# Four graph neural network layers over a dense adjacency matrix

A Trainium2 kernel in Tile, and a series of changes to it. Each change is traced through the code, then its result is given.

The kernel runs four layers in turn over 3,327 nodes padded to 26 blocks of 128, with layers 0 to 2 walking four column chunks of 832 and layer 3 walking node groups of six or seven blocks. TensorE accumulates each chunk's neighbour sums in PSUM over the 26 blocks; VectorE, ScalarE and GpSimd do the elementwise work, and each group's epilogue applies weights, residual and layer norm. Layer 1 is the heaviest: `pair_norms`, `pair_factors` and `aggregate` turn each block and chunk into weights, in a staggered loop that keeps three pairs of blocks in flight. Layer 2 also stores in `rank` a bounded neighbour position, which layer 3 turns into bf16 powers of two, or zero, for its matmuls. All ordering comes from tracked reads and writes of tiles and from pool slots that are released after a tile's last access.

## The inputs

The reference program's inputs, by name, type and shape:

~~~text
x: float32 [3327, 64]
adj: float32 [3327, 3327]
L0_gnn_W: float32 [64, 128]
L1_gnn_weight: float32 [64, 64]
L1_gnn_bias: float32 [64]
L2_gnn_W: float32 [128, 64]
L2_gnn_b: float32 [64]
L3_gnn_weight: float32 [64, 64]
L3_gnn_bias: float32 [64]
~~~

## The kernel

This version passes the check below.

~~~python
from contextlib import ExitStack
import concourse.bass as bass
import concourse.tile as tile
from concourse import mybir
from concourse._compat import with_exitstack
from concourse.masks import make_identity
FP = mybir.dt.float32
BF = mybir.dt.bfloat16
I32 = mybir.dt.int32
U16 = mybir.dt.uint16
U8 = mybir.dt.uint8
AF = mybir.ActivationFunctionType
ALU = mybir.AluOpType
AX = mybir.AxisListType
PSUM = bass.MemoryType.PSUM
N = 3327
P = 128
NB = 26
NP = NB * P
D = 64
CH = 832
HC = CH // 2
NCH = NP // CH
GROUPS = [(0, 6), (6, 13), (13, 19), (19, 26)]
GB = 7
LN_EPS = 1e-5
MIN_NORM = 1e-15
TANH_CLIP = 1.0 - 1e-5
N0 = 0.25
C1, C2, C3 = 0.666678, 0.39892487, 0.31451103
LN_SHIFT = 40
RSQRT_MAGIC = 1597463007.0
MAX_NEIGH = 100
@with_exitstack
def four_gnn_layers_kernel(
    ctx: ExitStack,
    tc: tile.TileContext,
    x: bass.AP,
    xt: bass.AP,
    adjt: bass.AP,
    w0t: bass.AP,
    w1: bass.AP,
    b1: bass.AP,
    w2: bass.AP,
    b2: bass.AP,
    w3: bass.AP,
    b3: bass.AP,
    out: bass.AP,
):
    nc = tc.nc
    const = ctx.enter_context(tc.tile_pool(name="const", bufs=1))
    nodes = ctx.enter_context(tc.tile_pool(name="nodes", bufs=1))
    small = ctx.enter_context(tc.tile_pool(name="small", bufs=2))
    adjp = ctx.enter_context(tc.tile_pool(name="adjp", bufs=3))
    wa0 = const.tile([D, D], FP, name="wa0")
    nc.scalar.dma_start(out=wa0, in_=w0t[0:D, :])
    wb0 = const.tile([D + 1, D + 1], FP, name="wb0")
    nc.gpsimd.memset(wb0, 0.0)
    nc.gpsimd.memset(wb0[D : D + 1, D : D + 1], 1.0)
    nc.scalar.dma_start(out=wb0[0:D, 0:D], in_=w0t[D : 2 * D, :])
    w1s = const.tile([D, D], FP, name="w1s")
    nc.scalar.dma_start(out=w1s, in_=w1)
    wa2 = const.tile([D, D], FP, name="wa2")
    nc.scalar.dma_start(out=wa2, in_=w2[0:D, :])
    wb2 = const.tile([D, D], FP, name="wb2")
    nc.scalar.dma_start(out=wb2, in_=w2[D : 2 * D, :])
    w3s = const.tile([D, D], FP, name="w3s")
    nc.scalar.dma_start(out=w3s, in_=w3)
    bias = {}
    for name, src in (("b1", b1), ("b2", b2), ("b3", b3)):
        bias[name] = const.tile([P, 1, D], FP, name=f"bias_{name}")
        nc.scalar.dma_start(out=bias[name][:, 0, :], in_=src.partition_broadcast(P))
    ident = const.tile([P, P], FP, name="ident")
    make_identity(nc, ident)
    exp_bias = const.tile([P, 1], FP, name="exp_bias")
    nc.gpsimd.memset(exp_bias, 0.5 * LN_SHIFT * 0.6931471805599453)
    tri = const.tile([P, P], BF, name="tri")
    nc.gpsimd.memset(tri, -1.0)
    nc.gpsimd.affine_select(
        out=tri, in_=tri, compare_op=ALU.is_gt, fill=0.0, base=0,
        pattern=[[-1, P]], channel_multiplier=1,
    )
    nc.gpsimd.affine_select(
        out=tri, in_=tri, compare_op=ALU.not_equal, fill=float(MAX_NEIGH), base=0,
        pattern=[[-1, P]], channel_multiplier=1,
    )
    minus = const.tile([P, P], BF, name="minus")
    nc.gpsimd.memset(minus, -1.0)
    deg = const.tile([P, NB], FP, name="deg")
    def load_adj(c, jb):
        t = adjp.tile([P, CH], FP, name="adj", tag="adj")
        nc.sync.dma_start(out=t, in_=adjt[c, jb])
        return t
    def col(t, nb):
        return t[:, 0:nb].unsqueeze(2).to_broadcast([P, nb, D])
    def rsqrt(v, nb):
        y = small.tile([P, GB], FP, name="rs_y", tag="rs_y")
        h = small.tile([P, GB], FP, name="rs_h", tag="rs_h")
        y, h, v = y[:, 0:nb], h[:, 0:nb], v[:, 0:nb]
        nc.vector.tensor_scalar(
            y.bitcast(I32), v.bitcast(I32), -0.5, RSQRT_MAGIC, op0=ALU.mult, op1=ALU.add
        )
        for _ in range(4):
            nc.vector.tensor_mul(h, v, y)
            nc.vector.tensor_mul(h, h, y)
            nc.vector.tensor_scalar(h, h, -0.5, 1.5, op0=ALU.mult, op1=ALU.add)
            nc.vector.tensor_mul(y, y, h)
        return y
    def layernorm(y, nb, dst):
        m = small.tile([P, GB], FP, name="ln_m", tag="ln_m")
        nc.vector.tensor_reduce(m[:, 0:nb], y, axis=AX.X, op=ALU.add)
        nc.vector.tensor_scalar(m[:, 0:nb], m[:, 0:nb], 1.0 / D, None, op0=ALU.mult)
        nc.vector.tensor_tensor(y, y, col(m, nb), op=ALU.subtract)
        sq = small.tile([P, GB, D], FP, name="sq", tag="sq")
        nc.scalar.activation(sq[:, 0:nb, :], y, AF.Square)
        v = small.tile([P, GB], FP, name="ln_v", tag="ln_v")
        nc.vector.tensor_reduce(v[:, 0:nb], sq[:, 0:nb, :], axis=AX.X, op=ALU.add)
        nc.vector.tensor_scalar(
            v[:, 0:nb], v[:, 0:nb], 1.0 / D, LN_EPS, op0=ALU.mult, op1=ALU.add
        )
        r = rsqrt(v, nb)
        nc.vector.tensor_tensor(dst, y, col(r, nb), op=ALU.mult)
    def sum_of_squares(v, nb, floor):
        sq = small.tile([P, GB, D], FP, name="sq", tag="sq")
        nc.scalar.activation(sq[:, 0:nb, :], v, AF.Square)
        s = small.tile([P, GB], FP, name="ss", tag="ss")
        nc.vector.tensor_reduce(s[:, 0:nb], sq[:, 0:nb, :], axis=AX.X, op=ALU.add)
        nc.vector.tensor_scalar_max(s[:, 0:nb], s[:, 0:nb], floor)
        return s
    def halves(t):
        return t.rearrange("p (h c) -> p h c", h=2)
    x1 = nodes.tile([P, NB, D + 2], FP, name="x1")
    x2 = nodes.tile([P, NB, D], FP, name="x2")
    feat1 = ctx.enter_context(tc.tile_pool(name="feat1", bufs=1))
    pair = ctx.enter_context(ExitStack())
    pairp = pair.enter_context(tc.tile_pool(name="pairp", bufs=1))
    rhs1 = pairp.tile([D + 2, NP], FP, name="rhs1")
    lden = pairp.tile([D + 2, NP], FP, name="lden")
    ld2 = pairp.tile([D + 2, NP], FP, name="ld2")
    with tc.tile_pool(name="l0", bufs=1) as l0, tc.tile_pool(
        name="l0acc", bufs=2, space=PSUM
    ) as accp, tc.tile_pool(name="l0ep", bufs=4, space=PSUM) as epp, tc.tile_pool(
        name="l0y", bufs=2
    ) as yp:
        x0 = nodes.tile([P, NB, D + 1], FP, name="x0")
        nc.scalar.dma_start(out=x0[:, :, 0:D], in_=x.rearrange("(c p) d -> p c d", p=P))
        nc.gpsimd.memset(x0[:, :, D : D + 1], 1.0)
        x0t = l0.tile([D, NP], FP, name="x0t")
        nc.scalar.dma_start(out=x0t, in_=xt)
        neigh = l0.tile([D + 1, NP], FP, name="neigh0")
        def epilogue0(b0, b1_):
            nb = b1_ - b0
            pa = epp.tile([P, 512], FP, name="pa", tag="ep")
            pb = epp.tile([P, 512], FP, name="pb", tag="ep")
            pa = pa[:, 0 : nb * D].rearrange("p (b f) -> p b f", f=D)
            pb = pb[:, 0 : nb * (D + 1)].rearrange("p (b f) -> p b f", f=D + 1)
            for k in range(nb):
                cols = bass.ts(b0 + k, P)
                nc.tensor.matmul(pa[:, k, :], lhsT=x0t[:, cols], rhs=wa0, start=True, stop=True)
                nc.tensor.matmul(pb[:, k, :], lhsT=neigh[:, cols], rhs=wb0, start=True, stop=True)
            nc.vector.tensor_copy(deg[:, b0:b1_], pb[:, :, D])
            rd = small.tile([P, GB], FP, name="rd", tag="rd")
            nc.vector.tensor_scalar_add(rd[:, 0:nb], deg[:, b0:b1_], 1.0)
            nc.vector.reciprocal(rd[:, 0:nb], rd[:, 0:nb])
            y = yp.tile([P, GB, D], FP, name="y0", tag="y")[:, 0:nb, :]
            nc.vector.tensor_tensor(y, pb[:, :, 0:D], col(rd, nb), op=ALU.mult)
            nc.vector.tensor_add(y, y, pa)
            nc.vector.tensor_add(y, y, x0[:, b0:b1_, 0:D])
            layernorm(y, nb, x1[:, b0:b1_, 0:D])
            sq = small.tile([P, GB, D], FP, name="sq", tag="sq")
            nc.scalar.activation(sq[:, 0:nb, :], x1[:, b0:b1_, 0:D], AF.Square)
            s = small.tile([P, GB], FP, name="ss", tag="ss")
            nc.vector.tensor_reduce(s[:, 0:nb], sq[:, 0:nb, :], axis=AX.X, op=ALU.add)
            nc.vector.memset(x1[:, b0:b1_, D : D + 1], 1.0)
            nc.vector.tensor_copy(x1[:, b0:b1_, D + 1], s[:, 0:nb])
            xb = yp.tile([P, GB, D + 2], FP, name="xb", tag="xb")
            nc.gpsimd.tensor_copy(xb[:, 0:nb, 0:D], x1[:, b0:b1_, 0:D])
            nc.gpsimd.tensor_copy(xb[:, 0:nb, D], s[:, 0:nb])
            nc.gpsimd.memset(xb[:, 0:nb, D + 1 : D + 2], 1.0)
            for k0 in range(0, nb, 4):
                kn = min(4, nb - k0)
                cols = bass.ds((b0 + k0) * P, kn * P)
                t1 = epp.tile([P, 512], FP, name="t1", tag="ep")
                t2 = epp.tile([P, 512], FP, name="t2", tag="ep")
                for k in range(kn):
                    nc.tensor.transpose(t1[0 : D + 2, bass.ts(k, P)], x1[:, b0 + k0 + k, :], ident)
                    nc.tensor.transpose(t2[0 : D + 2, bass.ts(k, P)], xb[:, k0 + k, :], ident)
                w = kn * P
                nc.vector.tensor_copy(rhs1[:, cols], t1[0 : D + 2, 0:w])
                nc.scalar.mul(lden[0:D, cols], t1[0:D, 0:w], -2.0)
                nc.scalar.copy(lden[D : D + 2, cols], t1[D : D + 2, 0:w])
                nc.scalar.mul(ld2[0:D, cols], t2[0:D, 0:w], -2.0)
                nc.scalar.copy(ld2[D : D + 2, cols], t2[D : D + 2, 0:w])
        for c in range(NCH):
            acc = accp.tile([P, 2, 512], FP, name="acc0", tag="acc")
            for jb in range(NB):
                a = load_adj(c, jb)
                for h in range(2):
                    nc.tensor.matmul(
                        acc[0 : D + 1, h, 0:HC], lhsT=x0[:, jb, :], rhs=a[:, bass.ts(h, HC)],
                        start=(jb == 0), stop=(jb == NB - 1),
                    )
            nc.scalar.copy(halves(neigh[:, bass.ts(c, CH)]), acc[0 : D + 1, :, 0:HC])
            epilogue0(*GROUPS[c])
    x2t = feat1.tile([D, NP], FP, name="x2t")
    with tc.tile_pool(name="l1", bufs=1) as l1, tc.tile_pool(
        name="l1w", bufs=2
    ) as wp, tc.tile_pool(name="l1y", bufs=1) as yp, tc.tile_pool(
        name="l1pair", bufs=2, space=PSUM
    ) as pp, tc.tile_pool(name="l1acc", bufs=1, space=PSUM) as accp, tc.tile_pool(
        name="l1ep", bufs=2, space=PSUM
    ) as epp:
        sums = l1.tile([D + 2, NP], FP, name="sums1")
        def pair_norms(c, jb):
            den = wp.tile([P, CH], FP, name="den", tag="den", bufs=6)
            d2 = wp.tile([P, CH], FP, name="d2", tag="d2", bufs=4)
            for h in range(2):
                cols = bass.ds(c * CH + h * HC, HC)
                pd = pp.tile([P, 512], FP, name="pd", tag="pd")
                pn = pp.tile([P, 512], FP, name="pn", tag="pn")
                nc.tensor.matmul(
                    pd[:, 0:HC], lhsT=lden[:, bass.ts(jb, P)], rhs=rhs1[:, cols], start=True, stop=True
                )
                nc.tensor.matmul(
                    pn[:, 0:HC], lhsT=ld2[:, bass.ts(jb, P)], rhs=rhs1[:, cols], start=True, stop=True
                )
                nc.vector.tensor_scalar_max(den[:, bass.ts(h, HC)], pd[:, 0:HC], MIN_NORM)
                nc.vector.tensor_scalar_max(d2[:, bass.ts(h, HC)], pn[:, 0:HC], 1e-16)
            p = wp.tile([P, CH], FP, name="p", tag="p", bufs=6)
            nc.gpsimd.tensor_mul(p, d2, den)
            q = wp.tile([P, CH], FP, name="q", tag="q", bufs=6)
            nc.scalar.activation(q, p, AF.Ln, scale=float(2.0**LN_SHIFT))
            return den, d2, p, q
        def pair_factors(den, d2, p, q):
            nc.scalar.activation(q, q, AF.Exp, bias=exp_bias, scale=-0.5)
            t = wp.tile([P, CH], FP, name="t", tag="t", bufs=3)
            nc.scalar.activation(t, q, AF.Square)
            nc.vector.tensor_mul(t, t, p)
            nc.vector.scalar_tensor_tensor(q, t, -3.0, q, op0=ALU.add, op1=ALU.mult)
            nc.vector.scalar_tensor_tensor(d2, d2, -0.5, q, op0=ALU.mult, op1=ALU.mult)
            nc.vector.tensor_scalar_min(den, d2, TANH_CLIP)
            return den, q, p, t
        def aggregate(jb, n, q, p, t, a, acc):
            nc.scalar.activation(p, n, AF.Ln, bias=1.0, scale=1.0)
            nc.scalar.activation(t, n, AF.Ln, bias=1.0, scale=-1.0)
            nc.gpsimd.tensor_sub(p, p, t)
            z = wp.tile([P, CH], FP, name="z", tag="z")
            nc.scalar.activation(z, n, AF.Square)
            s = wp.tile([P, CH], FP, name="s", tag="s")
            nc.scalar.activation(s, z, AF.Copy, bias=C2, scale=C3)
            nc.gpsimd.tensor_mul(s, s, z)
            nc.vector.scalar_tensor_tensor(s, s, C1, z, op0=ALU.add, op1=ALU.mult)
            nc.vector.scalar_tensor_tensor(s, s, 2.0, n, op0=ALU.add, op1=ALU.mult)
            near = wp.tile([P, CH], U8, name="near", tag="near")
            nc.vector.tensor_scalar(near, n, N0, None, op0=ALU.is_lt)
            nc.vector.copy_predicated(p, near, s)
            nc.gpsimd.tensor_mul(p, p, q)
            nc.vector.scalar_tensor_tensor(s, p, -0.25, a, op0=ALU.mult, op1=ALU.mult)
            for h in range(2):
                nc.tensor.matmul(
                    acc[0 : D + 2, h, 0:HC], lhsT=x1[:, jb, :], rhs=s[:, bass.ts(h, HC)],
                    start=(jb == 0), stop=(jb == NB - 1),
                )
        def epilogue1(b0, b1_):
            nb = b1_ - b0
            xs = x1[:, b0:b1_, 0:D]
            pm = epp.tile([P, 512], FP, name="pm", tag="ep")
            pm = pm[:, 0 : nb * (D + 2)].rearrange("p (b f) -> p b f", f=D + 2)
            for k in range(nb):
                nc.tensor.transpose(
                    pm[:, k, :], sums[:, bass.ts(b0 + k, P)], ident[0 : D + 2, 0 : D + 2]
                )
            m = yp.tile([P, GB, D + 2], FP, name="m1", tag="m1")[:, 0:nb, :]
            nc.scalar.copy(m, pm)
            y = yp.tile([P, GB, D], FP, name="y1", tag="y")[:, 0:nb, :]
            u = small.tile([P, GB], FP, name="u1", tag="u1")
            xm = small.tile([P, GB], FP, name="xm", tag="xm")
            nc.vector.tensor_mul(y, xs, m[:, :, 0:D])
            nc.vector.tensor_reduce(xm[:, 0:nb], y, axis=AX.X, op=ALU.add)
            nc.vector.tensor_add(u[:, 0:nb], m[:, :, D], m[:, :, D + 1])
            nc.vector.scalar_tensor_tensor(
                u[:, 0:nb], xm[:, 0:nb], -2.0, u[:, 0:nb], op0=ALU.mult, op1=ALU.add
            )
            om = small.tile([P, GB], FP, name="om", tag="om")
            nc.vector.tensor_scalar(
                om[:, 0:nb], x1[:, b0:b1_, D + 1], -1.0, 1.0, op0=ALU.mult, op1=ALU.add
            )
            sc = small.tile([P, GB], FP, name="sc", tag="sc")
            rd = small.tile([P, GB], FP, name="rd", tag="rd")
            nc.vector.tensor_scalar_max(rd[:, 0:nb], deg[:, b0:b1_], 1e-8)
            nc.vector.reciprocal(rd[:, 0:nb], rd[:, 0:nb])
            nc.vector.tensor_scalar_max(sc[:, 0:nb], om[:, 0:nb], MIN_NORM)
            nc.vector.tensor_mul(sc[:, 0:nb], sc[:, 0:nb], rd[:, 0:nb])
            agg = yp.tile([P, GB, D], FP, name="agg", tag="agg")[:, 0:nb, :]
            nc.vector.tensor_tensor(y, xs, col(u, nb), op=ALU.mult)
            nc.vector.tensor_tensor(agg, m[:, :, 0:D], col(om, nb), op=ALU.mult)
            nc.vector.tensor_sub(agg, agg, y)
            nc.vector.tensor_tensor(agg, agg, col(sc, nb), op=ALU.mult)
            aggt = yp.tile([D, GB * P], FP, name="aggt", tag="aggt")
            for k0 in range(0, nb, 4):
                kn = min(4, nb - k0)
                pt = epp.tile([P, 512], FP, name="pt", tag="ep")
                for k in range(kn):
                    nc.tensor.transpose(pt[0:D, bass.ts(k, P)], agg[:, k0 + k, :], ident)
                nc.scalar.copy(aggt[:, bass.ds(k0 * P, kn * P)], pt[0:D, 0 : kn * P])
            pv = epp.tile([P, 512], FP, name="pv", tag="ep")
            pv = pv[:, 0 : nb * D].rearrange("p (b f) -> p b f", f=D)
            for k in range(nb):
                nc.tensor.matmul(
                    pv[:, k, :], lhsT=aggt[:, bass.ts(k, P)], rhs=w1s, start=True, stop=True
                )
            nc.vector.tensor_tensor(
                y, pv, bias["b1"].to_broadcast([P, nb, D]), op=ALU.add
            )
            ss = sum_of_squares(y, nb, MIN_NORM * MIN_NORM)
            r = rsqrt(ss, nb)
            vn = small.tile([P, GB], FP, name="vn", tag="vn")
            nc.vector.tensor_mul(vn[:, 0:nb], ss[:, 0:nb], r)
            nc.scalar.activation(vn[:, 0:nb], vn[:, 0:nb], AF.Tanh)
            nc.vector.tensor_mul(vn[:, 0:nb], vn[:, 0:nb], r)
            nc.vector.tensor_tensor(y, y, col(vn, nb), op=ALU.mult)
            nc.vector.tensor_add(y, y, xs)
            layernorm(y, nb, x2[:, b0:b1_, :])
            for k0 in range(0, nb, 4):
                kn = min(4, nb - k0)
                pt = epp.tile([P, 512], FP, name="pt", tag="ep")
                for k in range(kn):
                    nc.tensor.transpose(pt[0:D, bass.ts(k, P)], x2[:, b0 + k0 + k, :], ident)
                nc.scalar.copy(x2t[:, bass.ds((b0 + k0) * P, kn * P)], pt[0:D, 0 : kn * P])
        for c in range(NCH):
            acc = accp.tile([P, 2, 512], FP, name="acc1", tag="acc")
            normed, factored = None, None
            for step in range(0, NB + 4, 2):
                last = factored
                factored = normed and [pair_factors(*v) for v in normed]
                normed = [pair_norms(c, jb) for jb in (step, step + 1)] if step < NB else None
                for k, v in enumerate(last or []):
                    jb = step - 4 + k
                    aggregate(jb, *v, load_adj(c, jb), acc)
            nc.scalar.copy(halves(sums[:, bass.ts(c, CH)]), acc[0 : D + 2, :, 0:HC])
            epilogue1(*GROUPS[c])
    pair.close()
    rankp = ctx.enter_context(tc.tile_pool(name="rankp", bufs=1))
    x3 = rankp.tile([P, NB, D], FP, name="x3")
    rank = rankp.tile([P, NB, NP], U8, name="rank")
    sup = rankp.tile([P, NB, 3 * D], BF, name="sup")
    with tc.tile_pool(name="l2", bufs=1) as l2, tc.tile_pool(
        name="l2m", bufs=3
    ) as mp, tc.tile_pool(name="l2y", bufs=2) as yp, tc.tile_pool(
        name="l2acc", bufs=1, space=PSUM
    ) as accp, tc.tile_pool(name="l2cnt", bufs=3, space=PSUM) as cntp, tc.tile_pool(
        name="l2ep", bufs=3, space=PSUM
    ) as epp:
        neigh = l2.tile([D, NP], FP, name="neigh2")
        def epilogue2(b0, b1_):
            nb = b1_ - b0
            pa = epp.tile([P, 512], FP, name="pa", tag="ep")
            pb = epp.tile([P, 512], FP, name="pb", tag="ep")
            pa = pa[:, 0 : nb * D].rearrange("p (b f) -> p b f", f=D)
            pb = pb[:, 0 : nb * D].rearrange("p (b f) -> p b f", f=D)
            for k in range(nb):
                cols = bass.ts(b0 + k, P)
                nc.tensor.matmul(pa[:, k, :], lhsT=x2t[:, cols], rhs=wa2, start=True, stop=True)
                nc.tensor.matmul(pb[:, k, :], lhsT=neigh[:, cols], rhs=wb2, start=True, stop=False)
                nc.tensor.matmul(pb[:, k, :], lhsT=x2t[:, cols], rhs=wb2, start=False, stop=True)
            rd = small.tile([P, GB], FP, name="rd", tag="rd")
            nc.vector.tensor_scalar(
                rd[:, 0:nb], deg[:, b0:b1_], 1.0, 1.0, op0=ALU.add, op1=ALU.max
            )
            nc.vector.reciprocal(rd[:, 0:nb], rd[:, 0:nb])
            y = yp.tile([P, GB, D], FP, name="y2", tag="y")[:, 0:nb, :]
            nc.vector.tensor_tensor(y, pb, col(rd, nb), op=ALU.mult)
            nc.vector.tensor_add(y, y, pa)
            nc.vector.tensor_tensor(y, y, bias["b2"].to_broadcast([P, nb, D]), op=ALU.add)
            nc.vector.tensor_scalar_max(y, y, 0.0)
            r = rsqrt(sum_of_squares(y, nb, 1e-24), nb)
            nc.vector.tensor_tensor(y, y, col(r, nb), op=ALU.mult)
            nc.vector.tensor_add(y, y, x2[:, b0:b1_, :])
            layernorm(y, nb, x3[:, b0:b1_, :])
            x3t = yp.tile([D, GB * P], FP, name="x3t", tag="x3t")
            for k0 in range(0, nb, 4):
                kn = min(4, nb - k0)
                pt = epp.tile([P, 512], FP, name="pt", tag="ep")
                for k in range(kn):
                    nc.tensor.transpose(pt[0:D, bass.ts(k, P)], x3[:, b0 + k0 + k, :], ident)
                nc.scalar.copy(x3t[:, bass.ds(k0 * P, kn * P)], pt[0:D, 0 : kn * P])
            ps = epp.tile([P, 512], FP, name="ps", tag="ep")
            ps = ps[:, 0 : nb * D].rearrange("p (b f) -> p b f", f=D)
            for k in range(nb):
                nc.tensor.matmul(
                    ps[:, k, :], lhsT=x3t[:, bass.ts(k, P)], rhs=w3s, start=True, stop=True
                )
            hi, mid, lo = (sup[:, b0:b1_, bass.ts(k, D)] for k in range(3))
            rest = yp.tile([P, GB, D], FP, name="rest", tag="rest")[:, 0:nb, :]
            nc.scalar.copy(hi, ps)
            nc.vector.tensor_sub(rest, ps, hi)
            nc.vector.tensor_copy(mid, rest)
            nc.vector.tensor_sub(lo, rest, mid)
        for c in range(NCH):
            acc = accp.tile([P, 2, 512], FP, name="acc2", tag="acc")
            after = None
            for jb in reversed(range(NB)):
                a = load_adj(c, jb)
                mask = mp.tile([P, CH], BF, name="mask", tag="mask")
                nc.vector.tensor_scalar(mask, a, 0.0, None, op0=ALU.not_equal)
                for h in range(2):
                    cols = bass.ts(h, HC)
                    nc.tensor.matmul(
                        acc[0:D, h, 0:HC], lhsT=x2[:, jb, :], rhs=a[:, cols],
                        start=(jb == NB - 1), stop=(jb == 0),
                    )
                    cnt = cntp.tile([P, 512], FP, name="cnt", tag="cnt")
                    nc.tensor.matmul(
                        cnt[:, 0:HC], lhsT=tri, rhs=mask[:, cols], start=True, stop=(after is None)
                    )
                    if after is not None:
                        nc.tensor.matmul(
                            cnt[:, 0:HC], lhsT=minus, rhs=after[:, cols], start=False, stop=True
                        )
                    nc.scalar.activation(
                        rank[:, jb, bass.ds(c * CH + h * HC, HC)], cnt[:, 0:HC], AF.Relu
                    )
                if after is None:
                    after = mask
                elif jb > 0:
                    more = mp.tile([P, CH], BF, name="after", tag="after")
                    nc.vector.tensor_add(more, after, mask)
                    after = more
            nc.scalar.copy(halves(neigh[:, bass.ts(c, CH)]), acc[0:D, :, 0:HC])
            epilogue2(*GROUPS[c])
    with tc.tile_pool(name="l3w", bufs=3) as wp, tc.tile_pool(
        name="l3y", bufs=2
    ) as yp, tc.tile_pool(name="l3p", bufs=4, space=PSUM) as pp:
        for g, (b0, b1_) in enumerate(GROUPS):
            nb = b1_ - b0
            y = yp.tile([P, GB, D], FP, name="y3", tag="y")[:, 0:nb, :]
            for ib in range(b0, b1_):
                bits = wp.tile([P, NB, P], U16, name="bits", tag="bits")
                src = rank[:, :, bass.ts(ib, P)]
                js = slice(0, 11)
                nc.vector.tensor_scalar(bits[:, js, :], src[:, js, :], 128.0, None, op0=ALU.mult)
                js = slice(11, 21)
                nc.scalar.mul(bits[:, js, :], src[:, js, :], 128.0)
                js = slice(21, NB)
                nc.gpsimd.tensor_scalar(bits[:, js, :], src[:, js, :], 128.0, None, op0=ALU.mult)
                po = pp.tile([P, 512], FP, name="po", tag="po")
                for jb in range(NB):
                    nc.tensor.matmul(
                        po[:, 0 : 3 * D], lhsT=bits[:, jb, :].bitcast(BF), rhs=sup[:, jb, :],
                        start=(jb == 0), stop=(jb == NB - 1),
                    )
                nc.vector.tensor_reduce(
                    y[:, ib - b0, :], po[:, 0 : 3 * D].rearrange("p (t f) -> p f t", t=3),
                    axis=AX.X, op=ALU.add,
                )
            nc.vector.tensor_scalar(y, y, float(2.0 ** (127 - MAX_NEIGH)), None, op0=ALU.mult)
            nc.vector.tensor_tensor(y, y, bias["b3"].to_broadcast([P, nb, D]), op=ALU.add)
            nc.vector.tensor_add(y, y, x3[:, b0:b1_, :])
            o = yp.tile([P, GB, D], FP, name="o", tag="o")
            layernorm(y, nb, o[:, 0:nb, :])
            full = min(b1_, N // P)
            nc.sync.dma_start(
                out=out[b0 * P : full * P, :].rearrange("(c p) d -> p c d", p=P),
                in_=o[:, 0 : full - b0, :],
            )
            if full < b1_:
                nc.sync.dma_start(out=out[full * P : N, :], in_=o[0 : N - full * P, nb - 1, :])
def kernel(**inputs):
    import numpy as _np
    import concourse.bacc as _bacc
    import concourse.tile as _tile
    from concourse import mybir as _mybir
    from concourse.bass_utils import run_bass_kernel_spmd as _run
    x = _np.asarray(inputs["x"])
    adj = _np.asarray(inputs["adj"])
    xp = _np.zeros((NP, D), x.dtype)
    xp[:N] = x
    adjt = _np.zeros((NP, NP), adj.dtype)
    adjt[:N, :N] = adj.T
    given = {
        "x": xp,
        "xt": xp.T,
        "adjt": adjt.reshape(NB, P, NCH, CH).transpose(2, 0, 1, 3),
        "w0t": _np.asarray(inputs["L0_gnn_W"]).T,
        "w1": inputs["L1_gnn_weight"],
        "b1": inputs["L1_gnn_bias"],
        "w2": inputs["L2_gnn_W"],
        "b2": inputs["L2_gnn_b"],
        "w3": inputs["L3_gnn_weight"],
        "b3": inputs["L3_gnn_bias"],
    }
    nc = _bacc.Bacc("TRN2", target_bir_lowering=False, num_devices=1)
    arrays, args = {}, []
    for name, a in given.items():
        a = _np.ascontiguousarray(a)
        arrays[f"in_{name}_dram"] = a
        args.append(
            nc.dram_tensor(
                f"in_{name}_dram", a.shape, _mybir.dt.from_np(a.dtype), kind="ExternalInput"
            ).ap()
        )
    args.append(nc.dram_tensor("out_0_dram", (N, D), FP, kind="ExternalOutput").ap())
    with _tile.TileContext(nc) as tc:
        four_gnn_layers_kernel(tc, *args)
    r = _run(nc, [arrays], core_ids=[0])
    return r.results[0]["out_0_dram"]
~~~

## The check

Each version is built for the chip and then run in the instruction-level simulator with its race detector on. The run must end, and the outputs must be finite and agree with the reference within bounds. A version can fail by a data race (a PSUM bank conflict among them), a semaphore race, a deadlock, NaN or inf, wrong values, a read of memory that it has not written, or a refusal by the build. The simulator fills memory that was never written with NaN and refuses most reads of bytes that still belong to an earlier tile. Tile gives a tile its slot at its first write; tiles of one tag take their slots in the order in which the code first writes them, while other ready work may be reordered; a deadlock over slots is found when the kernel is built.

## Change 1, to the kernel above

~~~diff
--- before.py
+++ after.py
@@ -51,7 +51,10 @@
     const = ctx.enter_context(tc.tile_pool(name="const", bufs=1))
     nodes = ctx.enter_context(tc.tile_pool(name="nodes", bufs=1))
     small = ctx.enter_context(tc.tile_pool(name="small", bufs=2))
-    adjp = ctx.enter_context(tc.tile_pool(name="adjp", bufs=3))
+    adjp = ctx.enter_context(tc.tile_pool(name="adjp", bufs=4))
+    x0 = nodes.tile([P, NB, D + 1], FP, name="x0")
+    nc.scalar.dma_start(out=x0[:, :, 0:D], in_=x.rearrange("(c p) d -> p c d", p=P))
+    nc.gpsimd.memset(x0[:, :, D : D + 1], 1.0)
     wa0 = const.tile([D, D], FP, name="wa0")
     nc.scalar.dma_start(out=wa0, in_=w0t[0:D, :])
     wb0 = const.tile([D + 1, D + 1], FP, name="wb0")
@@ -131,6 +134,7 @@
         return t.rearrange("p (h c) -> p h c", h=2)
     x1 = nodes.tile([P, NB, D + 2], FP, name="x1")
     x2 = nodes.tile([P, NB, D], FP, name="x2")
+    x3 = nodes.tile([P, NB, D], FP, name="x3")
     feat1 = ctx.enter_context(tc.tile_pool(name="feat1", bufs=1))
     pair = ctx.enter_context(ExitStack())
     pairp = pair.enter_context(tc.tile_pool(name="pairp", bufs=1))
@@ -142,9 +146,6 @@
     ) as accp, tc.tile_pool(name="l0ep", bufs=4, space=PSUM) as epp, tc.tile_pool(
         name="l0y", bufs=2
     ) as yp:
-        x0 = nodes.tile([P, NB, D + 1], FP, name="x0")
-        nc.scalar.dma_start(out=x0[:, :, 0:D], in_=x.rearrange("(c p) d -> p c d", p=P))
-        nc.gpsimd.memset(x0[:, :, D : D + 1], 1.0)
         x0t = l0.tile([D, NP], FP, name="x0t")
         nc.scalar.dma_start(out=x0t, in_=xt)
         neigh = l0.tile([D + 1, NP], FP, name="neigh0")
@@ -204,16 +205,16 @@
             epilogue0(*GROUPS[c])
     x2t = feat1.tile([D, NP], FP, name="x2t")
     with tc.tile_pool(name="l1", bufs=1) as l1, tc.tile_pool(
-        name="l1w", bufs=2
-    ) as wp, tc.tile_pool(name="l1y", bufs=1) as yp, tc.tile_pool(
+        name="l1w", bufs=3
+    ) as wp, tc.tile_pool(name="l1y", bufs=2) as yp, tc.tile_pool(
         name="l1pair", bufs=2, space=PSUM
     ) as pp, tc.tile_pool(name="l1acc", bufs=1, space=PSUM) as accp, tc.tile_pool(
         name="l1ep", bufs=2, space=PSUM
     ) as epp:
         sums = l1.tile([D + 2, NP], FP, name="sums1")
         def pair_norms(c, jb):
-            den = wp.tile([P, CH], FP, name="den", tag="den", bufs=6)
-            d2 = wp.tile([P, CH], FP, name="d2", tag="d2", bufs=4)
+            den = wp.tile([P, CH], FP, name="den", tag="den")
+            d2 = wp.tile([P, CH], FP, name="d2", tag="d2")
             for h in range(2):
                 cols = bass.ds(c * CH + h * HC, HC)
                 pd = pp.tile([P, 512], FP, name="pd", tag="pd")
@@ -226,14 +227,14 @@
                 )
                 nc.vector.tensor_scalar_max(den[:, bass.ts(h, HC)], pd[:, 0:HC], MIN_NORM)
                 nc.vector.tensor_scalar_max(d2[:, bass.ts(h, HC)], pn[:, 0:HC], 1e-16)
-            p = wp.tile([P, CH], FP, name="p", tag="p", bufs=6)
+            p = wp.tile([P, CH], FP, name="p", tag="p")
             nc.gpsimd.tensor_mul(p, d2, den)
-            q = wp.tile([P, CH], FP, name="q", tag="q", bufs=6)
+            q = wp.tile([P, CH], FP, name="q", tag="q")
             nc.scalar.activation(q, p, AF.Ln, scale=float(2.0**LN_SHIFT))
             return den, d2, p, q
         def pair_factors(den, d2, p, q):
             nc.scalar.activation(q, q, AF.Exp, bias=exp_bias, scale=-0.5)
-            t = wp.tile([P, CH], FP, name="t", tag="t", bufs=3)
+            t = wp.tile([P, CH], FP, name="t", tag="t")
             nc.scalar.activation(t, q, AF.Square)
             nc.vector.tensor_mul(t, t, p)
             nc.vector.scalar_tensor_tensor(q, t, -3.0, q, op0=ALU.add, op1=ALU.mult)
@@ -247,7 +248,7 @@
             z = wp.tile([P, CH], FP, name="z", tag="z")
             nc.scalar.activation(z, n, AF.Square)
             s = wp.tile([P, CH], FP, name="s", tag="s")
-            nc.scalar.activation(s, z, AF.Copy, bias=C2, scale=C3)
+            nc.vector.tensor_scalar(s, z, C3, C2, op0=ALU.mult, op1=ALU.add)
             nc.gpsimd.tensor_mul(s, s, z)
             nc.vector.scalar_tensor_tensor(s, s, C1, z, op0=ALU.add, op1=ALU.mult)
             nc.vector.scalar_tensor_tensor(s, s, 2.0, n, op0=ALU.add, op1=ALU.mult)
@@ -329,19 +330,17 @@
                 nc.scalar.copy(x2t[:, bass.ds((b0 + k0) * P, kn * P)], pt[0:D, 0 : kn * P])
         for c in range(NCH):
             acc = accp.tile([P, 2, 512], FP, name="acc1", tag="acc")
-            normed, factored = None, None
-            for step in range(0, NB + 4, 2):
-                last = factored
-                factored = normed and [pair_factors(*v) for v in normed]
-                normed = [pair_norms(c, jb) for jb in (step, step + 1)] if step < NB else None
-                for k, v in enumerate(last or []):
-                    jb = step - 4 + k
-                    aggregate(jb, *v, load_adj(c, jb), acc)
+            for j0 in range(0, NB, 2):
+                jbs = (j0, j0 + 1)
+                a = [load_adj(c, jb) for jb in jbs]
+                t = [pair_norms(c, jb) for jb in jbs]
+                t = [pair_factors(*v) for v in t]
+                for k, jb in enumerate(jbs):
+                    aggregate(jb, *t[k], a[k], acc)
             nc.scalar.copy(halves(sums[:, bass.ts(c, CH)]), acc[0 : D + 2, :, 0:HC])
             epilogue1(*GROUPS[c])
     pair.close()
     rankp = ctx.enter_context(tc.tile_pool(name="rankp", bufs=1))
-    x3 = rankp.tile([P, NB, D], FP, name="x3")
     rank = rankp.tile([P, NB, NP], U8, name="rank")
     sup = rankp.tile([P, NB, 3 * D], BF, name="sup")
     with tc.tile_pool(name="l2", bufs=1) as l2, tc.tile_pool(
@@ -437,12 +436,13 @@
             for ib in range(b0, b1_):
                 bits = wp.tile([P, NB, P], U16, name="bits", tag="bits")
                 src = rank[:, :, bass.ts(ib, P)]
-                js = slice(0, 11)
-                nc.vector.tensor_scalar(bits[:, js, :], src[:, js, :], 128.0, None, op0=ALU.mult)
-                js = slice(11, 21)
-                nc.scalar.mul(bits[:, js, :], src[:, js, :], 128.0)
-                js = slice(21, NB)
-                nc.gpsimd.tensor_scalar(bits[:, js, :], src[:, js, :], 128.0, None, op0=ALU.mult)
+                third = 9
+                for e, j0 in ((nc.vector, 0), (nc.scalar, third), (nc.gpsimd, 2 * third)):
+                    js = slice(j0, min(j0 + third, NB))
+                    if e is nc.scalar:
+                        nc.scalar.mul(bits[:, js, :], src[:, js, :], 128.0)
+                    else:
+                        e.tensor_scalar(bits[:, js, :], src[:, js, :], 128.0, None, op0=ALU.mult)
                 po = pp.tile([P, 512], FP, name="po", tag="po")
                 for jb in range(NB):
                     nc.tensor.matmul(
~~~

The change hoists `x0` and `x3` into early `nodes` tiles, resizes the `adjp`, `l1w` and `l1y` pools, replaces layer 1's staggered loop with a two-block loop, and reassigns some elementwise work. Two things are to be checked: whether three slots each of `den`, `d2`, `p` and `q` cover every tile live in one round, and whether the pools open beside `rank` fit in SBUF.

`pair_norms` first writes one tile each of `den`, `d2`, `p` and `q`, and a round calls it twice, so two tiles per tag are live against three slots. The third slot takes the next round's first tile. The tile after that waits for this round's first block: its `d2` is last read by `nc.vector.tensor_scalar_min(den, d2, TANH_CLIP)`, its `den`, `p` and `q` inside its `aggregate`. Those lines stand earlier in the code and need nothing from a later round, so every wait ends.

`pair.close()` ends `pairp` before `rankp` opens. In bytes per partition, tiles rounded to 32, `const` takes 3,520, `nodes` 26,976, `small` 4,288, `adjp` and `feat1` 13,312 each: 61,408. `rank` and `sup` add 96,512. Layer 2's own pools add 37,632, giving 195,552; layer 3's add 27,136, giving 185,056.

Layer 1 needs 61,408 plus 39,936, 13,312, 72,384 and 18,048, which is 205,088. The SBUF page of the Trainium skill gives about 208 KiB usable, 212,992 bytes, so all three layers fit. `t`, `z`, `s` and `near` also have three slots and are last read inside `aggregate`. The slices made with `third = 9` are 0 to 9, 9 to 18 and 18 to 26, so all 26 blocks of `bits` are written.

Verdict: it passes the check.

Result: the version passed the check.

## Change 2, to the kernel above

~~~diff
--- before.py
+++ after.py
@@ -329,14 +329,13 @@
                 nc.scalar.copy(x2t[:, bass.ds((b0 + k0) * P, kn * P)], pt[0:D, 0 : kn * P])
         for c in range(NCH):
             acc = accp.tile([P, 2, 512], FP, name="acc1", tag="acc")
-            normed, factored = None, None
-            for step in range(0, NB + 4, 2):
-                last = factored
-                factored = normed and [pair_factors(*v) for v in normed]
-                normed = [pair_norms(c, jb) for jb in (step, step + 1)] if step < NB else None
-                for k, v in enumerate(last or []):
-                    jb = step - 4 + k
-                    aggregate(jb, *v, load_adj(c, jb), acc)
+            for j0 in range(0, NB, 2):
+                jbs = (j0, j0 + 1)
+                a = [load_adj(c, jb) for jb in jbs]
+                t = [pair_norms(c, jb) for jb in jbs]
+                t = [pair_factors(*v) for v in t]
+                for k, jb in enumerate(jbs):
+                    aggregate(jb, *t[k], a[k], acc)
             nc.scalar.copy(halves(sums[:, bass.ts(c, CH)]), acc[0 : D + 2, :, 0:HC])
             epilogue1(*GROUPS[c])
     pair.close()
~~~

The change replaces layer 1's staggered loop with one that loads, norms, factors and aggregates two blocks per round, leaving every pool as it was. Two things are to be checked: whether the three `adj` slots serve two loads issued ahead of their `aggregate` calls, and whether the slots of `t`, `z` and `s` are released in the order in which later tiles need them.

`a = [load_adj(c, jb) for jb in jbs]` writes two `adj` tiles per round into three slots. The next round's first load takes the third slot, and its second waits for this round's first tile. That tile's only reader is `nc.vector.scalar_tensor_tensor(s, p, -0.25, a, op0=ALU.mult, op1=ALU.mult)` in this round's `aggregate`, which stands earlier and uses nothing of the next round. The loads therefore always obtain slots.

`t` has `bufs=3` and gains two tiles per round; the next round's second `t` waits for this round's first, last read by `nc.gpsimd.tensor_sub(p, p, t)`. `z` and `s` have two slots and gain one tile per `aggregate`, so block n+2 waits for block n: `z` ends at the line with `C1`, `s` at the two `acc` matmuls. Every wait points to an earlier block, and no circle forms.

`den`, `p` and `q` have six slots and `d2` four for two live tiles. The 13 rounds visit blocks 0 to 25 in order, so `start=(jb == 0)` and `stop=(jb == NB - 1)` enclose the full sum.

Verdict: it passes the check.

Result: the version passed the check.

## Change 3, to the kernel above

~~~diff
--- before.py
+++ after.py
@@ -131,6 +131,7 @@
         return t.rearrange("p (h c) -> p h c", h=2)
     x1 = nodes.tile([P, NB, D + 2], FP, name="x1")
     x2 = nodes.tile([P, NB, D], FP, name="x2")
+    x3 = nodes.tile([P, NB, D], FP, name="x3")
     feat1 = ctx.enter_context(tc.tile_pool(name="feat1", bufs=1))
     pair = ctx.enter_context(ExitStack())
     pairp = pair.enter_context(tc.tile_pool(name="pairp", bufs=1))
~~~

The change adds a tile named `x3` to the `nodes` pool and leaves the later `x3` of `rankp` in place. Two things are to be checked: whether every write and read of `x3` in layers 2 and 3 reaches the same tile, and whether the pools open during layer 1 fit in SBUF with what `nodes` then reserves.

`x3 = rankp.tile([P, NB, D], FP, name="x3")` runs after `pair.close()` and rebinds the name before any line uses it. `layernorm(y, nb, x3[:, b0:b1_, :])`, the transposes in `epilogue2` and layer 3's `tensor_add` all reach the `rankp` tile. The tile in `nodes` is neither written nor read, so the values agree.

`nodes` stays open for the whole kernel, and its new tag costs 26 × 64 × 4 = 6,656 bytes per partition. With tiles rounded to 32 bytes, `const` takes 3,520, `nodes` 26,976, `small` 4,288 and `adjp` 9,984. `feat1` takes 13,312, `pairp` 39,936 and `l1` 13,312, so 111,328 are held. `l1w` has 29 tiles of 3,328 bytes and two `near` tiles of 832, which is 98,176; the sum is 209,504.

`l1y` opens next and asks for 1,856 + 1,792 + 1,792 + 3,584 = 9,024 bytes, making 218,528. The SBUF page of the Trainium skill gives about 208 KiB usable, 212,992 bytes. Fewer than 4 KiB remain for `l1y`, so the build cannot place it.

Verdict: the build refuses it.

Result: the version was refused by the build.

~~~text
ValueError: Not enough space for pool "l1y" with 8.8125 kb per partition, max_allocated=0 in MemoryType.SB. There was 3.25 kb per partition left
  Pool allocated at kernel.py:209
  line 505, in kernel: four_gnn_layers_kernel(tc, *args)
~~~

## Change 4, to the kernel above

~~~diff
--- before.py
+++ after.py
@@ -204,8 +204,8 @@
             epilogue0(*GROUPS[c])
     x2t = feat1.tile([D, NP], FP, name="x2t")
     with tc.tile_pool(name="l1", bufs=1) as l1, tc.tile_pool(
-        name="l1w", bufs=2
-    ) as wp, tc.tile_pool(name="l1y", bufs=1) as yp, tc.tile_pool(
+        name="l1w", bufs=3
+    ) as wp, tc.tile_pool(name="l1y", bufs=2) as yp, tc.tile_pool(
         name="l1pair", bufs=2, space=PSUM
     ) as pp, tc.tile_pool(name="l1acc", bufs=1, space=PSUM) as accp, tc.tile_pool(
         name="l1ep", bufs=2, space=PSUM
~~~

The change raises the default buffer count of `l1w` from two to three and that of `l1y` from one to two. Two things are to be checked: whether layer 1's pools, together with `pairp`, `feat1` and the outer pools, fit in a partition of SBUF, and whether tags with their own `bufs`, such as `d2` and `t`, still have enough slots for the staggered loop.

`z`, `s` and `near` carry no `bufs` of their own, so in `l1w` only they grow to three slots. The pool then holds 6 + 4 + 6 + 6 + 3 + 3 + 3 = 31 tiles of 3,328 bytes and three of 832, or 105,664 bytes per partition. `l1y` doubles its 1,856 + 1,792 + 1,792 + 3,584 bytes to 18,048.

Around them stand `const` with 3,520 bytes, `nodes` 20,320, `small` 4,288, `adjp` 9,984, `feat1` 13,312, `pairp` 39,936 and `l1` 13,312, in all 104,672. `l1w` brings this to 210,336, still below the usable space of about 208 KiB. `l1y` would bring it to 228,384, so the space ends at `l1y`.

`d2` keeps four slots and `t` three. With one pair awaiting aggregation and another being factored, the fourth `t` waits for the first, which `aggregate` of the older pair frees without using the fourth. The slots of the staggered loop are sound; the build stops because `l1y` has no room.

Verdict: the build refuses it.

Result: the version was refused by the build.

~~~text
ValueError: Not enough space for pool "l1y" with 17.625 kb per partition, max_allocated=0 in MemoryType.SB. There was 2.4375 kb per partition left
  Pool allocated at kernel.py:208
  line 504, in kernel: four_gnn_layers_kernel(tc, *args)
~~~

## Change 5, on top of change 1

~~~diff
--- before.py
+++ after.py
@@ -146,6 +146,9 @@
     ) as accp, tc.tile_pool(name="l0ep", bufs=4, space=PSUM) as epp, tc.tile_pool(
         name="l0y", bufs=2
     ) as yp:
+        x0 = nodes.tile([P, NB, D + 1], FP, name="x0")
+        nc.scalar.dma_start(out=x0[:, :, 0:D], in_=x.rearrange("(c p) d -> p c d", p=P))
+        nc.gpsimd.memset(x0[:, :, D : D + 1], 1.0)
         x0t = l0.tile([D, NP], FP, name="x0t")
         nc.scalar.dma_start(out=x0t, in_=xt)
         neigh = l0.tile([D + 1, NP], FP, name="neigh0")
@@ -213,8 +216,8 @@
     ) as epp:
         sums = l1.tile([D + 2, NP], FP, name="sums1")
         def pair_norms(c, jb):
-            den = wp.tile([P, CH], FP, name="den", tag="den")
-            d2 = wp.tile([P, CH], FP, name="d2", tag="d2")
+            den = wp.tile([P, CH], FP, name="den", tag="den", bufs=6)
+            d2 = wp.tile([P, CH], FP, name="d2", tag="d2", bufs=4)
             for h in range(2):
                 cols = bass.ds(c * CH + h * HC, HC)
                 pd = pp.tile([P, 512], FP, name="pd", tag="pd")
@@ -227,9 +230,9 @@
                 )
                 nc.vector.tensor_scalar_max(den[:, bass.ts(h, HC)], pd[:, 0:HC], MIN_NORM)
                 nc.vector.tensor_scalar_max(d2[:, bass.ts(h, HC)], pn[:, 0:HC], 1e-16)
-            p = wp.tile([P, CH], FP, name="p", tag="p")
+            p = wp.tile([P, CH], FP, name="p", tag="p", bufs=6)
             nc.gpsimd.tensor_mul(p, d2, den)
-            q = wp.tile([P, CH], FP, name="q", tag="q")
+            q = wp.tile([P, CH], FP, name="q", tag="q", bufs=6)
             nc.scalar.activation(q, p, AF.Ln, scale=float(2.0**LN_SHIFT))
             return den, d2, p, q
         def pair_factors(den, d2, p, q):
@@ -330,13 +333,14 @@
                 nc.scalar.copy(x2t[:, bass.ds((b0 + k0) * P, kn * P)], pt[0:D, 0 : kn * P])
         for c in range(NCH):
             acc = accp.tile([P, 2, 512], FP, name="acc1", tag="acc")
-            for j0 in range(0, NB, 2):
-                jbs = (j0, j0 + 1)
-                a = [load_adj(c, jb) for jb in jbs]
-                t = [pair_norms(c, jb) for jb in jbs]
-                t = [pair_factors(*v) for v in t]
-                for k, jb in enumerate(jbs):
-                    aggregate(jb, *t[k], a[k], acc)
+            normed, factored = None, None
+            for step in range(0, NB + 4, 2):
+                last = factored
+                factored = normed and [pair_factors(*v) for v in normed]
+                normed = [pair_norms(c, jb) for jb in (step, step + 1)] if step < NB else None
+                for k, v in enumerate(last or []):
+                    jb = step - 4 + k
+                    aggregate(jb, *v, load_adj(c, jb), acc)
             nc.scalar.copy(halves(sums[:, bass.ts(c, CH)]), acc[0 : D + 2, :, 0:HC])
             epilogue1(*GROUPS[c])
     pair.close()
~~~

The change creates and loads `x0` a second time inside layer 0, restores larger buffer counts for `den`, `d2`, `p` and `q`, and brings back layer 1's staggered loop. Two things are to be checked: whether the second `x0` can obtain its place in `nodes` while the first is declared, and whether layer 1's pools fit in SBUF beside the outer ones.

Both `x0` tiles come from `nodes`, which has `bufs=1`, and share the variable name and `name="x0"`, so they share one tag and one slot of 6,784 bytes. The first tile is touched only by its ScalarE-issued load and its `memset`, because every later use sees the rebound name. The second tile's first write waits for those two accesses, both earlier and dependent on nothing after them. It obtains the slot, and `nodes` does not grow.

`const` takes 3,520 bytes per partition, `nodes` with `x0` to `x3` 26,976, `small` 4,288 and `adjp` with four slots 13,312. `feat1` adds 13,312, `pairp` 39,936 and `l1` 13,312, so 114,656 are held when `l1w` opens.

`l1w` now holds 6 + 4 + 6 + 6 tiles of `den`, `d2`, `p` and `q` and three each of `t`, `z` and `s`: 31 × 3,328 plus 3 × 832 for `near`, or 105,664. The sum is 220,320, above the space of about 208 KiB that the SBUF page of the Trainium skill gives as usable. The build cannot place `l1w`.

Verdict: the build refuses it.

Result: the version was refused by the build.

~~~text
ValueError: Not enough space for pool "l1w" with 103.1875 kb per partition, max_allocated=0 in MemoryType.SB. There was 95.875 kb per partition left
  Pool allocated at kernel.py:210
  line 508, in kernel: four_gnn_layers_kernel(tc, *args)
~~~

## Change 6, on top of change 1

~~~diff
--- before.py
+++ after.py
@@ -330,13 +330,14 @@
                 nc.scalar.copy(x2t[:, bass.ds((b0 + k0) * P, kn * P)], pt[0:D, 0 : kn * P])
         for c in range(NCH):
             acc = accp.tile([P, 2, 512], FP, name="acc1", tag="acc")
-            for j0 in range(0, NB, 2):
-                jbs = (j0, j0 + 1)
-                a = [load_adj(c, jb) for jb in jbs]
-                t = [pair_norms(c, jb) for jb in jbs]
-                t = [pair_factors(*v) for v in t]
-                for k, jb in enumerate(jbs):
-                    aggregate(jb, *t[k], a[k], acc)
+            normed, factored = None, None
+            for step in range(0, NB + 4, 2):
+                last = factored
+                factored = normed and [pair_factors(*v) for v in normed]
+                normed = [pair_norms(c, jb) for jb in (step, step + 1)] if step < NB else None
+                for k, v in enumerate(last or []):
+                    jb = step - 4 + k
+                    aggregate(jb, *v, load_adj(c, jb), acc)
             nc.scalar.copy(halves(sums[:, bass.ts(c, CH)]), acc[0 : D + 2, :, 0:HC])
             epilogue1(*GROUPS[c])
     pair.close()
~~~

The change brings back layer 1's staggered loop, in which norms, factors and aggregation of a pair fall in successive rounds, and keeps the pools' buffer counts. Two things are to be checked: whether `jb = step - 4 + k` matches each `aggregate` call to the block its tiles came from, and whether three slots of `den`, `p` and `q` hold all pairs in flight.

`for step in range(0, NB + 4, 2)` runs steps 0 to 28. Blocks `step` and `step + 1` are normed at `step`, factored at `step + 2` and become `last` at `step + 4`, so `jb = step - 4 + k` names their own block. The last pair, normed at step 24, is aggregated at step 28 as 24 and 25, so all 26 blocks lie between `start` and `stop`.

In code order three pairs, six tiles, of `den`, `p` and `q` overlap, against three slots. Block 3's `den` therefore waits for block 0's, which `aggregate` of block 0 releases although it is written later in the code. That `aggregate` needs only block 0's factored tiles, its `adj` tile, `x1`, `acc` and slots of `z`, `s` and `near`, so it is ready work and may be moved ahead.

Generally, norms of block j wait for aggregation of j−3, and for `d2` only for factoring of j−3. Factoring of j waits for norms of j and for a `t` freed by aggregation of j−3. Aggregation of j waits for its factors and for lower blocks. Counted on from chunk to chunk, block numbers never rise along a wait, so no circle closes.

Verdict: it passes the check.

Result: the version passed the check.

## Change 7, on top of change 1

~~~diff
--- before.py
+++ after.py
@@ -213,8 +213,8 @@
     ) as epp:
         sums = l1.tile([D + 2, NP], FP, name="sums1")
         def pair_norms(c, jb):
-            den = wp.tile([P, CH], FP, name="den", tag="den")
-            d2 = wp.tile([P, CH], FP, name="d2", tag="d2")
+            den = wp.tile([P, CH], FP, name="den", tag="den", bufs=6)
+            d2 = wp.tile([P, CH], FP, name="d2", tag="d2", bufs=4)
             for h in range(2):
                 cols = bass.ds(c * CH + h * HC, HC)
                 pd = pp.tile([P, 512], FP, name="pd", tag="pd")
@@ -227,9 +227,9 @@
                 )
                 nc.vector.tensor_scalar_max(den[:, bass.ts(h, HC)], pd[:, 0:HC], MIN_NORM)
                 nc.vector.tensor_scalar_max(d2[:, bass.ts(h, HC)], pn[:, 0:HC], 1e-16)
-            p = wp.tile([P, CH], FP, name="p", tag="p")
+            p = wp.tile([P, CH], FP, name="p", tag="p", bufs=6)
             nc.gpsimd.tensor_mul(p, d2, den)
-            q = wp.tile([P, CH], FP, name="q", tag="q")
+            q = wp.tile([P, CH], FP, name="q", tag="q", bufs=6)
             nc.scalar.activation(q, p, AF.Ln, scale=float(2.0**LN_SHIFT))
             return den, d2, p, q
         def pair_factors(den, d2, p, q):
~~~

The change gives `den`, `p` and `q` six buffers each and `d2` four in `pair_norms`, leaving the two-block loop of layer 1 alone. Two things are to be checked: whether the slots of `t`, `z` and `s`, left at the default count, keep pace with the tiles `pair_norms` produces, and whether layer 1's pools and those enclosing them fit in SBUF.

`t` is first written once per `pair_factors` call and `z`, `s` and `near` once per `aggregate`, each with the default three slots. A round makes two of each. The next round's second `t` waits for this round's first, which `nc.gpsimd.tensor_sub(p, p, t)` last reads; `z` and `s` of block n+3 wait for block n. All of these readers stand earlier in the code and use nothing of later blocks, so the slots keep pace with `pair_norms`.

`const` takes 3,520 bytes per partition, `nodes` with four node tiles 26,976, `small` 4,288 and `adjp` with four slots 13,312, together 48,096. `feat1` adds 13,312, `pairp` 39,936 and `l1` 13,312, so 114,656 are held when `l1w` opens.

`l1w` counts 6 + 4 + 6 + 6 + 3 + 3 + 3 = 31 tiles of 832 × 4 = 3,328 bytes, plus three `near` tiles of 832, which is 105,664. The total of 220,320 exceeds the usable space of about 208 KiB before `l1y` is even placed. The build stops at `l1w`.

Verdict: the build refuses it.

Result: the version was refused by the build.

~~~text
ValueError: Not enough space for pool "l1w" with 103.1875 kb per partition, max_allocated=0 in MemoryType.SB. There was 95.875 kb per partition left
  Pool allocated at kernel.py:207
  line 504, in kernel: four_gnn_layers_kernel(tc, *args)
~~~
